# A change to a kernel

A Trainium2 kernel in raw Bass. Each change is traced through the code before it is run; then its result is given, and at the end why.

## The inputs

From the reference program:

~~~python
kernel_name = 'mk_lm_tower_d4_tok_ids256_r4_a9d2ee'
~~~

The reference program's inputs, by name, type and shape:

~~~text
x: int32 [16, 256]
L0_tok_emb: float32 [50257, 64]
L0_tok_W: float32 [64, 64, 9]
L0_tok_b: float32 [64]
L0_attn_Wq: float32 [64, 64]
L0_attn_Wkv: float32 [128, 64]
L0_attn_Wproj: float32 [64, 64]
L0_attn_bproj: float32 [64]
L0_ffn_route_id: int32 [64]
L0_ffn_Wi: float32 [128, 64]
L0_ffn_bi: float32 [128]
L0_ffn_Wr: float32 [2, 16, 128, 128]
L0_ffn_br: float32 [2, 16, 128]
L0_ffn_Ws: float32 [2, 1, 128, 128]
L0_ffn_bs: float32 [2, 1, 128]
L0_ffn_Wo: float32 [64, 128]
L0_ffn_bo: float32 [64]
L1_attn_Wq: float32 [64, 64]
L1_attn_bq: float32 [64]
L1_attn_Wk: float32 [64, 64]
L1_attn_bk: float32 [64]
L1_attn_Wv: float32 [64, 64]
L1_attn_bv: float32 [64]
L1_attn_Wl: float32 [64, 64]
L1_attn_bl: float32 [64]
L1_attn_gamma: float32 [64]
L1_attn_beta: float32 [64]
L1_ffn_gamma: float32 [64]
L1_ffn_beta: float32 [64]
L1_ffn_Wr: float32 [64, 8]
L1_ffn_br: float32 [8]
L1_ffn_W1: float32 [8, 64, 128]
L1_ffn_b1: float32 [8, 128]
L1_ffn_W2: float32 [8, 128, 64]
L1_ffn_b2: float32 [8, 64]
L2_attn_W_Q: float32 [256, 64]
L2_attn_W_K: float32 [64, 64]
L2_attn_W_V: float32 [64, 64]
L2_attn_wq: float32 [4, 64]
L2_attn_wk: float32 [64]
L2_attn_wv: float32 [64]
L2_attn_Wg0: float32 [64, 128]
L2_attn_bg0: float32 [64]
L2_attn_Wg1: float32 [64, 128]
L2_attn_bg1: float32 [64]
L2_attn_Wout: float32 [64, 128]
L2_attn_bout: float32 [64]
L2_ffn_router_w: float32 [8, 64]
L2_ffn_w1: float32 [8, 64, 64]
L2_ffn_b1: float32 [8, 64]
L2_ffn_w2: float32 [8, 64, 64]
L2_ffn_b2: float32 [8, 64]
L3_attn_h0: float32 [64, 64, 1]
L3_attn_numerators: float32 [2, 64, 64, 8]
L3_attn_denumerator: float32 [64, 64, 8]
L3_ffn_attention_mask: float32 [8, 1, 1, 1024]
L3_ffn_wr: float32 [64, 1]
L3_ffn_br: float32 [1]
L3_ffn_w1: float32 [64, 256]
L3_ffn_b1: float32 [256]
L3_ffn_w2: float32 [256, 64]
L3_ffn_b2: float32 [64]
~~~

## The kernel

This version passes the check below. Parts that the changes do not touch are left out, as marked.

~~~python
from contextlib import ExitStack
import concourse.bass as bass
from concourse import mybir
F32 = mybir.dt.float32
BF16 = mybir.dt.bfloat16
I32 = mybir.dt.int32
ALU = mybir.AluOpType
ACT = mybir.ActivationFunctionType
AX = mybir.AxisListType.X
P = 128
B, T, D = 16, 256, 64
CHUNKS = B // 2
U = T // P
G4 = 2 * U
CW = G4 * D
W = 4
ITERS = CHUNKS // W
# ... lines 18 to 23 left out
def bcast(ap, axis, n):
    ap = ap.unsqueeze(axis)
    shape = list(ap.shape)
    shape[axis] = n
    return ap.broadcast_to(shape)
# ... lines 29 to 42 left out
def staircase(engine, stages, depth, then=None):
# ... lines 44 to 57 left out
        nc.tensor.transpose(bank[:, 0:P], C["ident"], C["ident"])
class NormBuffers:
    def __init__(self, nc, ctx, prefix):
        def buf(name, shape):
            return ctx.enter_context(nc.sbuf_tensor(f"{prefix}_{name}", shape, F32))
        n = W * G4
        self.st = buf("halves", [P, n, 6])
        self.gap, self.mean, self.var, self.rstd = (buf(x, [P, n]) for x in ("gap", "mean", "var", "rstd"))
        self.xc, self.xn = buf("xc", [P, W, G4, D]), buf("xn", [P, W, G4, D])
class Norm:
    def __init__(self, nc, prefix, buffers):
        self.S = semaphores(nc, prefix, NORM_SEMAPHORES)
        self.st, self.gap, self.mean, self.var, self.rstd, self.xc, self.xn = (
            buffers.st, buffers.gap, buffers.mean, buffers.var, buffers.rstd, buffers.xc, buffers.xn)
        self.prepared, self.centre_only = False, False
        self.gain, self.eps = 1.0, EPS
def norm_stats(nc, v, S, x_of, N, it):
# ... lines 75 to 80 left out
    nc.vector.tensor_tensor(N.gap[:], mean_e, mean_o, ALU.subtract).then_inc(S["norm_sums"], 1)
    nc.vector.tensor_tensor(N.mean[:], mean_e, mean_o, ALU.add).then_inc(S["norm_sums"], 1)
# ... lines 83 to 85 left out
    nc.vector.tensor_scalar(N.mean[:], N.mean[:], 0.5, None, ALU.mult).then_inc(S["norm_scaled"], 1)
# ... lines 87 to 89 left out
def norm_rstd(nc, pool, S, C, N, it):
    pool.wait_ge(S["norm_var"], it + 1)
    nc.gpsimd.tensor_tensor(N.rstd[:], N.var[:], C.minus_half[:], ALU.pow).then_inc(S["norm_rstd"], 1)
def norm_centre(nc, v, S, x_of, N, xc):
    for w in range(W):
        nc.vector.tensor_tensor(xc[:, w], x_of(w), bcast(N.mean[:, w * G4:(w + 1) * G4], 2, D), ALU.subtract)\
            .then_inc(S["norm_centred"], 1)
def norm_apply(nc, v, S, x_of, N, xc, xn, it):
    norm_centre(nc, v, S, x_of, N, xc)
    for w in range(W):
        v.wait_ge(S["norm_centred"], it * W + w + 1)
# ... lines 101 to 113 stand in the diff
    norm_rstd(nc, pool, C.next_norm.S, C, C.next_norm, 0)
def token_convolution(nc, H, PS, C, dram):
    with ExitStack() as ctx:
        S = semaphores(nc, "tok",
                        "ids windows_read winT_low winT_high winT_ps0 winT_ps1 winT2_low winT2_high "
                        "tailT yT_ps yT y_ps h_new")
        sb = lambda name, shape, dt=F32: ctx.enter_context(nc.sbuf_tensor(name, shape, dt))
        ids = sb("tok_ids", [P, CHUNKS * G4], I32)
# ... lines 122 to 139 left out
        def _(pool):
            pool.wait_ge(S["ids"], 16)
            for it in range(ITERS):
                for w in range(W):
                    if it * W + w >= slots:
                        pool.wait_ge(S["windows_read"], it * W + w - slots + 1)
                    for g in range(G4):
                        at = (it * W + w) * G4 + g
                        nc.gpsimd.indirect_dma_start(
                            win[:, (it * W + w) % slots, g, :], None, dram["emb"],
                            bass.IndirectOffsetOnAxis(ap=ids[:, at:at + 1], axis=0)).then_inc(gathered[it * W + w], 16)
            prepare_next_rstd(nc, pool, C)
        @block.tensor
        def _(pe):
            ident = C["ident"]
            pe.wait_ge(C.sem("base"), C.count("base"))
            for it in range(ITERS):
                for r in range(KC // 2):
                    for w in range(W):
                        if r == 0:
                            pe.wait_ge(gathered[it * W + w], 16 * G4)
# ... lines 161 to 197 left out
        def _(act):
            with act.Fori(0, ITERS) as it:
                for w in range(W):
                    act.wait_ge(S["winT_ps0"], it * W + w + 1)
                    nc.scalar.copy(winT[:, w, 1, :], PS[w][:, 1, :]).then_inc(S["winT_high"], 1)
                for w in range(W):
                    act.wait_ge(S["winT_ps1"], it * W + w + 1)
                    nc.scalar.copy(winT[:, w, 3, :], PS[w][:, 1, :]).then_inc(S["winT2_high"], 1)
                for w in range(W):
                    act.wait_ge(S["windows_read"], it * W + w + 1)
                    nc.scalar.copy(tailT[:, w], PS[w][:, 0, 0:U * P]).then_inc(S["tailT"], 1)
                for w in range(W):
                    act.wait_ge(S["yT_ps"], it * W + w + 1)
                    nc.scalar.copy(yT[:, w, :], PS[w][:, 1, 0:U * P]).then_inc(S["yT"], 1)
# ... lines 212 to 232 left out
def linear_attention(nc, H, PS, C, dram):
    with ExitStack() as ctx:
        S = semaphores(nc, "lin",
                        "ones qk_ps neg expneg qk ctx_ps cm attn_ps den inv aT proj_ps proj h_new xT_ps xT v_ps "
                        "v1")
        sb = lambda name, shape, dt=F32: ctx.enter_context(nc.sbuf_tensor("lin_" + name, shape, dt))
        N, xc, xn = C.norm, C.norm.xc, C.norm.xn
# ... lines 240 to 249 left out
        hx = lambda it: (lambda w: groups(chunk_of(H, it, w)))
# ... lines 251 to 268 left out
        def _(v):
# ... lines 270 to 291 left out
            def invert(it, w):
                v.wait_ge(S["den"], it * W + w + 1)
                nc.vector.reciprocal(inv[:, w], num[:, w]).then_inc(S["inv"], 1)
# ... lines 295 to 335 left out
        def _(pe):
            ident = C["ident"]
# ... lines 338 to 384 left out
SEGS = 2 * T // SEG
RW = 2 * HID + 2
class Experts:
    def __init__(self, nc, ctx, dram):
# ... lines 389 to 394 left out
        self.bias = ctx.enter_context(nc.sbuf_tensor("rff_bias", [P, CHUNKS, 2, SEGS], F32))
# ... lines 396 to 414 left out
def routed_ffn(nc, H, PS, C, dram):
    with ExitStack() as ctx:
        S = semaphores(nc, "rff",
                        "h_new z0_ps z1_ps z0 z1 o_ps xT_ps xT hid_ps h0 h1 h2 oT_ps oT")
        sb = lambda name, shape, dt=F32: ctx.enter_context(nc.sbuf_tensor("rff_" + name, shape, dt))
        N, xc, xn = C.norm, C.norm.xc, C.norm.xn
        S.update(N.S)
        bias = C.experts.bias
# ... lines 423 to 427 left out
        hx = lambda it: (lambda w: groups(chunk_of(H, it, w)))
# ... lines 429 to 473 left out
        def _(act):
            act.wait_ge(C.sem("early"), C.count("early"))
            with act.Fori(0, ITERS) as it:
                for w in range(W):
                    act.wait_ge(S["xT_ps"], it * W + w + 1)
                    nc.scalar.copy(xT[:, w], PS[w][:, 0, 0:U * P]).then_inc(S["xT"], 1)
                for w in range(W):
                    act.wait_ge(S["hid_ps"], (it * W + w) * 2 + 2)
                    nc.scalar.activation(hT[0][:, w].rearrange("p (h n) -> p h n", h=2), PS[w][:, :, 0:T], ACT.Relu,
                                         bias=C["rff_bi"]).then_inc(S["h0"], 1)
                for w in range(W):
                    act.wait_ge(S["z0"], it * W + w + 1)
                    nc.scalar.activation(hT[1][:, w], hT[1][:, w], ACT.Relu).then_inc(S["h1"], 1)
                for w in range(W):
                    act.wait_ge(S["z1"], it * W + w + 1)
                    nc.scalar.activation(hT[2][:, w], hT[2][:, w], ACT.Relu).then_inc(S["h2"], 1)
# ... lines 490 to 494 left out
        def _(pe):
            ident = C["ident"]
            first = C["rff_wi"]
            pe.wait_ge(C.sem("early"), C.count("early"))
            for it in range(ITERS):
                for w in range(W):
                    pe.wait_ge(S["normed"], it * W + w + 1)
# ... lines 502 to 537 left out
def batchnorm_attention(nc, H, PS, C, dram):
    with ExitStack() as ctx:
        S = semaphores(nc, "bna",
                        "zeros h_plus_x bn_var bn_rstd v_ps v score_ps top bound probT_ps probT_low inv out_ps "
                        "scaled attn FT no_sum lower_sum halves aggregated sum1_ps sum1_moved sum2 sum2_ps spread_ps "
                        "bn_mean bn_gap bn_spread bn_gain centred y_ps h_new xT_ps xT qk_ps qk prob probT_high aT_ps aT attnT_ps y")
        sb = lambda name, shape, dt=F32: ctx.enter_context(nc.sbuf_tensor("bna_" + name, shape, dt))
        N, xc, xn = C.norm, C.norm.xc, C.norm.xn
# ... lines 546 to 552 left out
        prob = sb("prob", [P, W, 4, T])
        probT = sb("probT", [P, W, 2, 2 * T])
        aT = sb("aT", [P, W, T])
# ... lines 556 to 562 stand in the diff
        both = sb("both", [P, 2])
        mean, var, gain = sb("bn_mean", [P, 1]), sb("bn_var", [P, 1]), sb("bn_gain", [P, 1])
        gap, shift = sb("bn_gap", [P, 1]), sb("bn_shift", [P, 1])
        block = ctx.enter_context(nc.Block())
        hx = lambda it: (lambda w: groups(chunk_of(H, it, w)))
        TOKENS = B * T
        lower, upper = slice(0, D), slice(D, P)
        y_banks = [PS[0][:, 1, 0:CW], PS[1][:, 0, 0:CW], PS[1][:, 1, 0:CW]]
# ... lines 571 to 575 left out
        def _(pool):
            nc.gpsimd.memset(q[:], 0.0).then_inc(S["zeros"], 1)
            nc.gpsimd.memset(v[:], 0.0).then_inc(S["zeros"], 1)
            def add_x(it):
                for w in range(W):
                    pool.wait_ge(S["normed"], it * W + w + 1)
                    x = hx(it)(w)
                    nc.gpsimd.tensor_tensor(x, x, xn[:, w], ALU.add).then_inc(S["h_plus_x"], 1)
# ... lines 584 to 593 left out
        def _(vec):
            vec.wait_ge(S["zeros"], 2)
            vec.wait_ge(C.sem("early"), C.count("early"))
            def add_bv(it, w):
                vec.wait_ge(S["v_ps"], it * W + w + 1)
                ps = PS[w][:, 1, 0:CW].rearrange("p (u h f) -> p u h f", u=U, h=2)
# ... lines 600 to 614 left out
            def scale_rows(it, w):
                vec.wait_ge(S["inv"], it * W + w + 1)
                vec.wait_ge(S["out_ps"], it * W + w + 1)
                nc.vector.tensor_tensor(scaled[:, w].rearrange("p (u h) f -> p u h f", u=U),
                                        PS[w][:, 1, 0:CW].rearrange("p (u h f) -> p u h f", u=U, h=2),
                                        bcast(inv[:, w].rearrange("p (h u) -> p u h", h=2), 3, D), ALU.mult)\
                    .then_inc(S["scaled"], 1)
            def add_bl(it, w):
                vec.wait_ge(S["scaled"], it * W + w + 1)
                nc.vector.tensor_tensor(attn[:, w], scaled[:, w], bcast(C["bna_bl"], 1, G4), ALU.add)\
                    .then_inc(S["attn"], 1)
            def channel_sums(it, w):
                c, of = it * W + w, FT[:, bass.ds(it * (W * T) + w * T, T)]
                vec.wait_ge(S["FT"], c + 1)
# ... lines 629 to 635 stand in the diff
                      (6, channel_sums)]
            nc.vector.memset(running[:, 0:1], 0.0).then_inc(S["lower_sum"], 1)
            def then(it, ahead, n):
                if ahead and n == 4:
                    norm_stats(nc, vec, S, hx(it + 1), N, it + 1)
                if ahead and n == 5:
                    vec.wait_ge(S["h_plus_x"], it * W + W)
                    norm_apply(nc, vec, S, hx(it + 1), N, xc, xn, it + 1)
            if not N.prepared:
                norm_stats(nc, vec, S, hx(0), N, 0)
                norm_apply(nc, vec, S, hx(0), N, xc, xn, 0)
            staircase(vec, stages, 7, then)
# ... lines 648 to 654 stand in the diff
            vec.wait_ge(S["spread_ps"], 1)
            nc.vector.tensor_scalar(gap[:], PS[0][:, 0, 4:5], 0.5, None, ALU.mult).then_inc(S["bn_gap"], 1)
            nc.vector.tensor_scalar(var[:], PS[0][:, 0, 3:4], 0.5, EPS, ALU.mult, ALU.add).then_inc(S["bn_spread"], 1)
# ... lines 658 to 662 left out
            nc.vector.tensor_scalar(mean[:], PS[0][:, 0, 1:2], 1.0 / TOKENS, None, ALU.mult).then_inc(S["bn_mean"], 1)
            vec.wait_ge(S["bn_mean"], 1)
            nc.vector.tensor_tensor(shift[:], shift[:], mean[:], ALU.subtract).then_inc(S["bn_mean"], 1)
# ... lines 666 to 678 left out
            for c in range(CHUNKS):
                at = slice(c * CW, (c + 1) * CW)
                vec.wait_ge(S["y_ps"], c + 1)
                nc.vector.tensor_tensor(H[:, at], H[:, at], y_banks[c % 3], ALU.add).then_inc(S["h_new"], 1)
# ... lines 683 to 689 left out
        def _(act):
            act.wait_ge(S["zeros"], 2)
            act.wait_ge(C.sem("early"), C.count("early"))
            def copy_xT(it, w):
                act.wait_ge(S["xT_ps"], it * W + w + 1)
                nc.scalar.copy(xT[:, w], PS[w][:, 0, 0:U * P]).then_inc(S["xT"], 1)
            def add_bqk(it, w):
                act.wait_ge(S["qk_ps"], it * W + w + 1)
                for half in range(2):
                    rows = slice(half * D, (half + 1) * D)
                    nc.scalar.activation(q[rows, w, half, :], PS[w][rows, 0, 0:T], ACT.Identity,
                                         bias=C["bna_bq"][rows, :])
# ... lines 702 to 710 left out
            def copy_probT(it, w):
                act.wait_ge(S["probT_ps"], it * W + w + 1)
                nc.scalar.copy(probT[:, w, 1, :], PS[w][:, 1, :]).then_inc(S["probT_high"], 1)
            def copy_aT(it, w):
                act.wait_ge(S["aT_ps"], it * W + w + 1)
                nc.scalar.copy(aT[:, w], PS[w][:, 0, 0:T]).then_inc(S["aT"], 1)
            def copy_FT(it, w):
                act.wait_ge(S["attnT_ps"], it * W + w + 1)
                nc.scalar.copy(FT[:, bass.ds(it * (W * T) + w * T, T)], PS[w][:, 0, 0:T]).then_inc(S["FT"], 1)
            stages = [(6, copy_FT), (4, copy_aT), (3, copy_probT), (2, exponentials), (1, add_bqk), (0, copy_xT)]
# ... lines 721 to 737 stand in the diff
            pe.wait_ge(C.sem("base"), C.count("base"))
            pe.wait_ge(C.sem("early"), C.count("early"))
            def turn_x(it, w):
                pe.wait_ge(S["normed"], it * W + w + 1)
                if later(it):
                    pe.wait_ge(S["FT"], it * W + (w + 1 - W))
                for u in range(U):
                    ins = nc.tensor.transpose(PS[w][:, 0, u * P:(u + 1) * P],
                                              xn[:, w, 2 * u:2 * u + 2, :].rearrange("p g f -> p (g f)"), ident)
# ... lines 747 to 797 left out
            halves = C["bna_halves"].rearrange("p (k n) -> p k n", k=3)
            def spectra(s):
                for k in range(2):
                    C.filter.transform(pe, C, s, k, [PS[2 + k][:, c, :] for c in range(2)])
            pe.wait_ge(S["FT"], CHUNKS)
# ... lines 803 to 807 left out
            nc.tensor.matmul(PS[0][:, 0, 1:2], halves[upper, 1, :], total1[upper, :], start=True, stop=True)\
                .then_inc(S["sum2_ps"], 1)
            pe.wait_ge(S["aggregated"], 1)
            nc.tensor.matmul(PS[0][:, 0, 2:4], halves[:, 0, :], both[:], start=True, stop=True)
            nc.tensor.matmul(PS[0][:, 0, 4:5], halves[:, 2, :], both[:, 0:1], start=True, stop=True)\
                .then_inc(S["spread_ps"], 1)
            spectra(1)
            for c in range(CHUNKS):
                pe.wait_ge(S["y"], c + 1)
                if c >= 3:
# ... lines 818 to 827 stand in the diff
PAIR = 2 * T
NP = CHUNKS // 2
class GateBuffers:
    def __init__(self, sb):
        small, wide = [P, W * G4], [P, W * G4, E8]
# ... lines 833 to 838 left out
        self.nc, self.v, self.S, self.t = nc, v, S, t
# ... lines 840 to 870 left out
        self.stats, self.apply, self.turn, self.copy, self.logits, self.gate, self.parts, self.expand = (
            stats, apply, turn, copy, logits, gate, parts, expand)
# ... lines 873 to 876 left out
def gelu_moe(nc, H, PS, C, dram, pre, hid, again):
# ... lines 878 to 880 left out
    with ExitStack() as ctx:
        S = semaphores(nc, pre,
                       "y_ps h_plus_x h_new gw_read yT b2_split b2 logit_ps exp gate parts parts_zero identb "
                       "gT_ps gT gelu gate_ps gw sel xT_ps xT hid_ps")
        sb = lambda name, shape, dt=F32: ctx.enter_context(nc.sbuf_tensor(f"{pre}_{name}", shape, dt))
        N, xc, xn = C.norm, C.norm.xc, C.norm.xn
# ... lines 887 to 889 left out
        parts = sb("parts", [P, W * 2, D // (U * E8), U * E8], BF16)
# ... lines 891 to 893 left out
        identb = sb("identb", [P, P], BF16)
        b2b, b2r = sb("b2b", [P, PARTS, D], BF16), [sb(f"b2r{k}", [P, D]) for k in range(2)]
        g = sb("g", [P, 2, 2, PAIR])
# ... lines 897 to 903 stand in the diff
        pair_of = lambda ap, pair: ap[:, pair * PAIR:(pair + 1) * PAIR]
        banks = [PS[k // 2][:, k % 2, :] for k in range(2 * W)]
        hid_bank, gate_bank, y_bank, ahead_bank = banks[0:3], banks[3:5], banks[5:7], banks[7]
        ahead_logits = ahead_bank[:, 0:W * G4 * E8]
        lane = lambda half, n=D: slice(half * D, half * D + n)
        steps = [(pair, s) for pair in range(NP) for s in range(SL)]
        n_round = len(steps) // ITERS
        @block.sync
        def _(sp):
            C.load(sp, "win" if again else "rat")
        @block.gpsimd
        def _(pool):
            nc.gpsimd.memset(parts[:], 0.0).then_inc(S["parts_zero"], 1)
            def add_x(it):
                for w in range(W):
# ... lines 919 to 937 stand in the diff
            gating = Gating(nc, v, S, C["prio"], t)
            def gate_logits(it):
                v.wait_ge(S["logit_ps"], it + 1)
                gating.first(it, ahead_logits.rearrange("p (g e) -> p g e", e=E8), bcast(C[pre + "_br"], 1, W * G4))
            def split_gates(it):
                w = t.w[:].rearrange("p (n u) e -> p n (u e)", u=U)
                split(S["parts"], it * 5, w, [parts[:, :, k, :] for k in range(PARTS)], rest)
            def split(ready, n0, src, out, tmp):
                nc.vector.tensor_copy(out[0], src).then_inc(ready, 1)
                v.wait_ge(ready, n0 + 1)
                nc.vector.tensor_tensor(tmp[0][:], src, out[0], ALU.subtract).then_inc(ready, 1)
# ... lines 949 to 951 left out
                nc.vector.tensor_tensor(tmp[1][:], tmp[0][:], out[1], ALU.subtract).then_inc(ready, 1)
                v.wait_ge(ready, n0 + 4)
                nc.vector.tensor_copy(out[2], tmp[1][:]).then_inc(ready, 1)
            def expand(it, k):
                v.wait_ge(S["gT_ps"], it + 1)
                for w in (2 * k, 2 * k + 1):
                    c = it * W + w
                    nc.vector.tensor_tensor(gT[:, c * T:(c + 1) * T].rearrange("p (u q) -> p u q", u=U),
                                            bcast(ahead_bank[:, w * P:(w + 1) * P], 1, U),
                                            bcast(C["gmask"], 2, P), ALU.mult).then_inc(S["gT"], 1)
            def ahead(it, i):
# ... lines 963 to 969 stand in the diff
                    gating.second(it)
                if plan.gate[2] == i:
# ... lines 972 to 976 left out
            def add_output(pair):
                v.wait_ge(S["y_ps"], pair + 1)
                if not again:
                    v.wait_ge(S["h_plus_x"], 2 * pair + 2)
                x = pair_of(H, pair)
# ... lines 982 to 984 left out
            nc.vector.tensor_copy(identb[:], C["ident"]).then_inc(S["identb"], 1)
            v.wait_ge(S["parts_zero"], 1)
# ... lines 987 to 992 stand in the diff
            split_gates(0)
            for k in range(2):
                expand(0, k)
            for i, (pair, s) in enumerate(steps):
                for half in range(2):
# ... lines 998 to 1001 left out
                        v.wait_ge(S["gw_read"], i - 1)
                    nc.vector.tensor_tensor(gw[:, i % 2, half, :], g[:, i % 2, half, :], gate_bank[half], ALU.mult)\
# ... lines 1004 to 1020 stand in the diff
        def _(act):
            b1 = C[pre + "_b1"]
            def copy_x(it, k):
                act.wait_ge(S["xT_ps"], it * 2 + k + 1)
                out = pair_of(xT, it * 2 + k)
                if again:
                    ins = nc.scalar.activation(out, ahead_bank, ACT.Identity, bias=C[pre + "_beta"],
                                               scale=C[pre + "_gamma"])
                else:
                    ins = nc.scalar.copy(out, ahead_bank)
# ... lines 1031 to 1034 left out
            def copy_output(pair):
                act.wait_ge(S["gw_read"], (pair + 1) * SL)
                nc.scalar.copy(yT[:, pair % 2], y_bank[pair % 2]).then_inc(S["yT"], 1)
            act.wait_ge(C.sem(pre), C.count(pre))
# ... lines 1039 to 1051 stand in the diff
                    n = 2 * i + half + 1
                    act.wait_ge(S["hid_ps"], n)
                    if i >= 2:
# ... lines 1055 to 1063 stand in the diff
                if i < n_round:
                    for k in range(2):
                        if plan.copy[k] == i:
# ... lines 1067 to 1071 left out
        def _(pe):
            ident = C["ident"]
# ... lines 1074 to 1077 left out
            def turn_x(it, k):
                for w in (2 * k, 2 * k + 1):
                    pe.wait_ge(S["normed"], it * W + w + 1)
# ... lines 1081 to 1096 left out
            def turn_parts(it):
                pe.wait_ge(S["parts"], it * 5 + 5)
# ... lines 1099 to 1133 left out
            def turn_output(pair):
                pe.wait_ge(S["yT"], pair + 1)
                for k in range(2 * U):
                    ins = nc.tensor.transpose(y_bank[pair % 2][:, k * P:(k + 1) * P], yT[:, pair % 2, k * P:(k + 1) * P],
                                              ident)
                ins.then_inc(S["y_ps"], 1)
            pe.wait_ge(C.sem("base"), C.count("base"))
            pe.wait_ge(C.sem(pre), C.count(pre))
            def spectra(s):
# ... lines 1143 to 1162 stand in the diff
            pe.wait_ge(S["sel"], 1)
            pe.wait_ge(S["b2_split"], 5)
            gates(0)
            for i, (pair, s) in enumerate(steps):
                if i == n_round - 1:
# ... lines 1168 to 1206 left out
def window_attention(nc, H, PS, C, dram):
    with ExitStack() as ctx:
        S = semaphores(nc, "win",
                        "zeros kv_ms kv_rms ms rms roped v pv_ps0 pv_ps1 tables masks mixed_ps mixed squares kv_sums square_sums kv_rmsed rmsed "
                        "rope_terms qT_ps qT score_ps top shifted prob probT_ps probT inv O0 O1 "
                        "back_terms0 back_terms1 turned0 turned1 OT_ps OT y_ps biased h_new xT_ps xT kv_ps kv q_ps kT_ps kT")
        sb = lambda name, shape, dt=F32: ctx.enter_context(nc.sbuf_tensor("win_" + name, shape, dt))
        N, xc, xn = C.norm, C.norm.xc, C.norm.xn
# ... lines 1215 to 1244 left out
        x_of = lambda c: groups(H[:, c * CW:(c + 1) * CW])
# ... lines 1246 to 1304 left out
        def _(vec):
# ... lines 1306 to 1315 left out
            nc.vector.tensor_copy(identb[:], C["ident"]).then_inc(S["masks"], 1)
# ... lines 1317 to 1337 left out
            def scale_kv(c):
                vec.wait_ge(S["kv_rms"], c + 1)
                x = qkv[:, c % W, QG:].rearrange("p g h f -> p h g f")
                nc.vector.tensor_tensor(x, x, bcast(of_kv(rms[:, c % W]), 3, D), ALU.mult).then_inc(S["kv_rmsed"], 1)
            def scale_q(c):
                w = c % W
                vec.wait_ge(S["rms"], c + 1)
                nc.vector.tensor_tensor(qkv[:, w, 0:QG].rearrange("p g h f -> p h g f"),
                                        PS[w][:].rearrange("p h (g f) -> p h g f", f=D),
                                        bcast(of_q(rms[:, w]), 3, D), ALU.mult).then_inc(S["rmsed"], 1)
            def rotate(c):
# ... lines 1349 to 1352 left out
                nc.vector.tensor_tensor(a, x, bcast(cosw[:], 1, 2), ALU.mult).then_inc(S["rope_terms"], 1)
# ... lines 1354 to 1359 left out
            def row_tops(c):
# ... lines 1361 to 1366 left out
                nc.vector.tensor_tensor(e[:, c % 2].rearrange("p (h b) k -> p h b k", h=2), s, bcast(t, 3, SPAN),
                                        ALU.subtract).then_inc(S["shifted"], 1)
            def scale_rows(c, half):
# ... lines 1370 to 1375 left out
                nc.vector.tensor_tensor(O[:, c % 2, :, half].rearrange("p (i g) f -> p i g f", i=2), o[:, :, :, 0:D],
                                        bcast(r, 3, D), ALU.mult).then_inc(S["O0"] if half == 0 else S["O1"], 1)
# ... lines 1378 to 1383 left out
            def normalise(c):
# ... lines 1385 to 1389 left out
                nc.vector.tensor_tensor(xc[:, w], x_of(c), bcast(N.mean[:, at], 2, D), ALU.subtract)\
                    .then_inc(S["norm_centred"], 1)
                vec.wait_ge(S["norm_centred"], c + 1)
                vec.wait_ge(S["norm_rstd"], 2)
                nc.vector.tensor_tensor(xn[:, w], xc[:, w], bcast(N.rstd[:, at], 2, D), ALU.mult)\
                    .then_inc(S["normed"], 1)
            def then(n):
                if n == 62:
                    norm_stats(nc, vec, S, lambda w: x_of(W + w), N, 1)
                if n == 588:
                    vec.wait_ge(S["h_new"], W)
                    vec.wait_ge(S["xT_ps"], CHUNKS)
# ... lines 1402 to 1407 stand in the diff
            vec.wait_ge(S["h_new"], CHUNKS)
        @block.scalar
        def _(act):
            act.wait_ge(C.sem("win"), C.count("win"))
            act.wait_ge(S["zeros"], 5)
            def copy_xT(c):
                act.wait_ge(S["xT_ps"], c + 1)
                nc.scalar.copy(xT[:, c % W], PS[c % W][:, 0, 0:T]).then_inc(S["xT"], 1)
# ... lines 1416 to 1426 left out
            def copy_kT(c):
                act.wait_ge(S["kT_ps"], c + 1)
                nc.scalar.copy(kT[:, c % W, WIN:], PS[c % W][:, 0, 0:T]).then_inc(S["kT"], 1)
            def copy_qT(c):
                act.wait_ge(S["qT_ps"], c + 1)
                act.wait_ge(S["tables"], 3)
                for j in range(HEADS):
                    ins = nc.scalar.activation(
                        qT[:, c % 2, :, j, :].rearrange("p (u b) q -> p u b q", u=U),
                        PS[c % W][:, :, j * P:(j + 1) * P].rearrange("p u (b q) -> p u b q", q=BLK), ACT.Copy,
                        scale=wqk[:, j:j + 1])
# ... lines 1438 to 1454 left out
        def _(pe):
            ident = C["ident"]
            wq, wkv = C["win_qkv"][:, 0:HEADS * D], C["win_qkv"][:, HEADS * D:]
            pe.wait_ge(C.sem("win"), C.count("win"))
            def turn_x(c):
                w = c % W
                pe.wait_ge(S["normed"], c + 1)
# ... lines 1462 to 1489 left out
            def halves(ap):
# ... lines 1491 to 1583 left out
def gelu_moe_64(nc, H, PS, C, dram):
    gelu_moe(nc, H, PS, C, dram, "m2", 64, False)
ORDER = 8
TAPS = ORDER + 1
LT = T // 2
PAIRS = D // 2
# ... lines 1590 to 1595 stand in the diff
        self.ht = ctx.enter_context(nc.sbuf_tensor("rat_ht", [P, 2, D * D], F32))
        self.inv = work.enter_context(nc.sbuf_tensor("rat_inv", [P, STEPS, STEP], F32))
        self.taps = self.inv[:].rearrange("p s n -> p (s n)")
        self.raw = {}
# ... lines 1600 to 1602 left out
        self.made, self.moved = ([sem(f"{x}{k}") for k in range(2)] for x in ("made", "moved"))
    def hold(self, ctx, steps):
        raw = ctx.enter_context(self.nc.sbuf_tensor(f"rat_raw{steps[0]}", [P, len(steps), 2, 2, STEP], F32))
        for k, s in enumerate(steps):
            self.raw[s] = raw[:, k]
    def load(self, sp):
        sp.dma_start(self.taps, self.dram["rat_taps"]).then_inc(self.loaded, 16)
    def of(self, s):
        return self.ht[:, :, s * STEP:(s + 1) * STEP]
    def transform(self, pe, C, s, k, to):
# ... lines 1613 to 1615 left out
        if s:
            pe.wait_ge(self.moved[k], s)
        for c in range(2):
# ... lines 1619 to 1630 stand in the diff
        self.nc.scalar.activation(self.of(s), self.raw[s][:, 1], ACT.Square).then_inc(self.squared, 1)
    def ratio(self, pool, s, scratch):
        pool.wait_ge(self.moved[0], s + 1)
        pool.wait_ge(self.squared, s + 1)
        of = self.of(s)
        self.nc.gpsimd.tensor_tensor(self.inv[:, s], of[:, 0], of[:, 1], ALU.add).then_inc(self.power, 1)
        num, den = self.raw[s][:, 0], self.raw[s][:, 1]
        if s:
            pool.wait_ge(self.sums, 2 * s)
        self.nc.gpsimd.tensor_tensor(scratch, bcast(num[:, 1], 1, 2), den, ALU.mult).then_inc(self.terms, 1)
        pool.wait_ge(self.terms, 2 * s + 1)
        self.nc.gpsimd.tensor_tensor(den, bcast(num[:, 0], 1, 2), den, ALU.mult).then_inc(self.terms, 1)
        pool.wait_ge(self.power, s + 1)
        pool.wait_ge(self.terms, 2 * s + 2)
        self.nc.gpsimd.tensor_tensor(of[:, 0], den[:, 0], scratch[:, 1], ALU.add).then_inc(self.sums, 1)
        self.nc.gpsimd.tensor_tensor(of[:, 1], scratch[:, 0], den[:, 1], ALU.subtract).then_inc(self.sums, 1)
    def invert(self, v, n):
        s, k = n // 4, n % 4
        at = self.inv[:, s, k * P:(k + 1) * P]
        v.wait_ge(self.power, s + 1)
        self.nc.vector.reciprocal(at, at).then_inc(self.inverted, 1)
    def scale(self, pool, s):
        pool.wait_ge(self.inverted, 4 * s + 4)
        pool.wait_ge(self.sums, 2 * s + 2)
        self.nc.gpsimd.tensor_tensor(self.of(s), self.of(s), bcast(self.inv[:, s], 1, 2), ALU.mult).then_inc(self.ready, 1)
def rational_convolution(nc, H, PS, C, dram):
    with ExitStack() as ctx:
        S = semaphores(nc, "rat",
                        "zeros xf_ps xf_act xf_dve nyq nyq_done hf_ps bias hf_re hf_im ends prod_ps prod_even "
                        "prod_odd prodT_ps x1 Y out_ps h_new")
        sb = lambda name, shape, dt=F32: ctx.enter_context(nc.sbuf_tensor("rat_" + name, shape, dt))
        N, xc, xn = C.norm, C.norm.xc, C.norm.xn
# ... lines 1663 to 1674 left out
        bias = sb("bias", [P, PAIRS])
        banks = [PS[k // 2][:, k % 2, :] for k in range(2 * W)]
        block = ctx.enter_context(nc.Block())
        x_of = lambda c: groups(H[:, c * CW:(c + 1) * CW])
# ... lines 1679 to 1701 left out
        def _(v):
            v.wait_ge(C.sem("rat"), C.count("rat"))
            if not N.prepared:
                norm_stats(nc, v, S, x_of, N, 0)
# ... lines 1706 to 1719 stand in the diff
            norm_stats(nc, v, S, lambda w: x_of(W + w), N, 1)
            move_xf(1)
            for c in (W, W + 1):
# ... lines 1723 to 1726 left out
            signs = bcast(C["rat_signs"], 1, PAIRS)
# ... lines 1728 to 1744 left out
            for g in range(PAIRS // 2):
# ... lines 1746 to 1750 left out
                nc.vector.tensor_tensor(bias[:, two], im[:, :, 1, 0], level[:, two], ALU.add).then_inc(S["bias"], 1)
# ... lines 1752 to 1759 left out
            with v.Fori(0, LT // 8 // 8) as it:
                for r in range(4):
                    v.wait_ge(S["prod_ps"], it * 8 + 2 * r + 1)
                    nc.vector.tensor_copy(prod[:, :, bass.ds(it * 64 + 16 * r, 8)],
                                          banks[2 * r].rearrange("p (l n) -> p n l", l=8)).then_inc(S["prod_even"], 1)
# ... lines 1765 to 1781 left out
        def _(act):
            act.wait_ge(C.sem("rat"), C.count("rat"))
            def move_xf(c):
                act.wait_ge(S["xf_ps"], c + 1)
                copy_xf(nc.scalar.copy, c).then_inc(S["xf_act"], 1)
            def real_parts(g):
# ... lines 1788 to 1792 left out
                act.wait_ge(S["bias"], g + 1)
# ... lines 1794 to 1803 left out
            with act.Fori(0, LT // 8 // 8) as it:
                for r in range(4):
                    act.wait_ge(S["prod_ps"], it * 8 + 2 * r + 2)
                    nc.scalar.copy(prod[:, :, bass.ds(it * 64 + 16 * r + 8, 8)],
                                   banks[2 * r + 1].rearrange("p (l n) -> p n l", l=8)).then_inc(S["prod_odd"], 1)
# ... lines 1809 to 1816 left out
        def _(pe):
            ident = C["ident"]
# ... lines 1819 to 1900 left out
def depth_ffn(nc, H, PS, C, dram):
    with ExitStack() as ctx:
        S = semaphores(nc, "dep",
                        "stored h_plus_x wb own wn compared rank taken scale y_ps ys h_new xT_ps xT wb_ps hid0_ps "
                        "hid1_ps hid0 hid1 yT_ps yT")
        sb = lambda name, shape, dt=F32: ctx.enter_context(nc.sbuf_tensor("dep_" + name, shape, dt))
        N, xc, xn = C.norm, C.norm.xc, C.norm.xn
# ... lines 1908 to 1912 left out
        junk = sb("junk", [P, 2, 2, T])
        larger, equal = sb("larger", [P, W, 2 * U]), sb("equal", [P, W, 2 * U])
        scale = sb("scale", [P, W, 2 * U])
# ... lines 1916 to 1919 left out
        hx = lambda it: (lambda w: groups(chunk_of(H, it, w)))
# ... lines 1921 to 1932 left out
        def _(pool):
            def add_x(it):
                for w in range(W):
                    pool.wait_ge(S["normed"], it * W + w + 1)
                    x = hx(it)(w)
                    nc.gpsimd.tensor_tensor(x, x, xn[:, w], ALU.add).then_inc(S["h_plus_x"], 1)
# ... lines 1939 to 1952 left out
                    nc.vector.tensor_tensor(own[:, w], wb[:, w], bcast(C["ident"], 1, 2 * U), ALU.mult)\
# ... lines 1954 to 1977 left out
                nc.vector.tensor_tensor(scale[:], scale[:], wn[:], ALU.mult).then_inc(S["scale"], 1)
# ... lines 1979 to 2000 left out
        def _(act):
            act.wait_ge(C.sem("dep"), C.count("dep"))
            with act.Fori(0, ITERS) as it:
# ... lines 2004 to 2006 left out
                for w in range(W):
                    act.wait_ge(S["wb_ps"], it * W + w + 1)
                    nc.scalar.activation(wb[:, w].rearrange("p k q -> p (k q)"), PS[w][:, 1, :], ACT.Identity,
                                         bias=C["dep_br"]).then_inc(S["wb"], 1)
                for w in range(W):
                    for s in range(SLABS):
                        act.wait_ge(S["hid0_ps"] if s == 0 else S["hid1_ps"], it * W + w + 1)
                        nc.scalar.activation(hid[:, w, s, :], PS[w][:, s, :], ACT.Gelu_apprx_tanh,
                                             bias=C["dep_b1"][:, s:s + 1]).then_inc(S["hid0"] if s == 0 else S["hid1"], 1)
# ... lines 2016 to 2020 left out
        def _(pe):
            ident = C["ident"]
# ... lines 2023 to 2069 left out
def lay_out(np, x):
# ... lines 2071 to 2104 left out
    lower, upper = np.kron([[1], [0]], np.tile(eye, 2)), np.kron([[0], [1]], np.tile(eye, 2))
# ... lines 2106 to 2212 left out
        at, where = 0, {}
# ... lines 2214 to 2259 left out
def tower(nc, dram, layout, out):
    with ExitStack() as ctx:
        H = ctx.enter_context(nc.sbuf_tensor("H", [P, CHUNKS * CW], F32))
        PS = [ctx.enter_context(nc.psum_tensor(f"PS{w}", [P, 2, 512], F32)) for w in range(W)]
        C = Packed(nc, ctx, layout, dram)
        minus_half = ctx.enter_context(nc.sbuf_tensor("minus_half", [P, W * G4], F32))
        C.minus_half = minus_half
        const = ctx.enter_context(nc.semaphore("const"))
        C.out = out
# ... lines 2269 to 2288 left out
        twice = norms[stages.index(gelu_moe_128)]
        twice.gain, twice.eps = 1.0 + EPS, EPS * EPS
        for stage in stages:
            if stage is batchnorm_attention:
                filter_ctx = ctx.enter_context(ExitStack())
# ... lines 2294 to 2300 stand in the diff
            C.norm = norms[stages.index(stage)]
            C.next_norm = norms[(stages.index(stage) + 1) % len(stages)]
            with nc.cleanup_on_exit():
                stage(nc, H, PS, C, dram)
            if stage is routed_ffn:
                experts_ctx.close()
            if stage is gelu_moe_128:
                raw_ctx.close()
# ... lines 2309 to 2325 left out
~~~

## The check

Each version is built for the chip and then run in the instruction-level simulator with its race detector on. The run must end, and the outputs must be finite and agree with the reference within bounds. A version can fail by a data race, a semaphore race, a deadlock, NaN or inf, wrong values, a read of memory that it has not written, or a refusal by the build. The simulator fills memory that was never written with NaN and refuses most reads of bytes that still belong to an earlier tile.

## Change 1, to the kernel above

~~~diff
--- before.py
+++ after.py
@@ -101,13 +101,23 @@
         v.wait_ge(S["norm_rstd"], it + 1)
         nc.vector.tensor_tensor(xn[:, w], xc[:, w], bcast(N.rstd[:, w * G4:(w + 1) * G4], 2, D), ALU.mult)\
             .then_inc(S["normed"], 1)
-def prepare_next(nc, v, H, C, stats, apply):
+def norm_apply_fused(nc, v, S, x_of, N, xn, it):
+    v.wait_ge(S["norm_rstd"], it + 1)
+    for w in range(W):
+        for g in range(G4):
+            at = slice(w * G4 + g, w * G4 + g + 1)
+            ins = nc.vector.tensor_scalar(xn[:, w, g], x_of(w)[:, g, :], N.mean[:, at], N.rstd[:, at],
+                                          ALU.subtract, ALU.mult)
+        ins.then_inc(S["normed"], 1)
+def prepare_next(nc, v, H, C, stats, apply, fused=False):
     N, x_of = C.next_norm, lambda w: groups(chunk_of(H, 0, w))
     N.prepared = True
     if stats:
         norm_stats(nc, v, N.S, x_of, N, 0)
     if apply and N.centre_only:
         norm_centre(nc, v, N.S, x_of, N, N.xc)
+    elif apply and fused:
+        norm_apply_fused(nc, v, N.S, x_of, N, N.xn, 0)
     elif apply:
         norm_apply(nc, v, N.S, x_of, N, N.xc, N.xn, 0)
 def prepare_next_rstd(nc, pool, C):
@@ -556,7 +566,6 @@
         scaled = sb("scaled", [P, W, G4, D])
         attn = sb("attn", [P, W, G4, D])
         FT = sb("FT", [P, CHUNKS * T])
-        junk = sb("junk", [P, CHUNKS * T])
         running = sb("running", [D, CHUNKS + 1])
         total1, total2 = sb("total1", [P, 1]), sb("total2", [P, 1])
         halves_of = sb("halves_of", [P, CHUNKS, 6])
@@ -629,7 +638,7 @@
                 nc.vector.bn_stats(halves_of[:, bass.ds(c, 1), :].rearrange("p o k -> p (o k)"), of)\
                     .then_inc(S["halves"], 1)
                 vec.wait_ge(S["lower_sum"], c + 1)
-                nc.vector.tensor_scalar(junk[lower, bass.ds(it * (W * T) + w * T, T)], of[lower, :], 0.0,
+                nc.vector.tensor_scalar(of[lower, :], of[lower, :], 0.0,
                                         running[:, bass.ds(c, 1)], ALU.add, ALU.add,
                                         accum_out=running[:, bass.ds(c + 1, 1)]).then_inc(S["lower_sum"], 1)
             stages = [(5, scale_rows), (5, add_bl), (3, copy_probT), (2, row_tops), (2, bounds), (1, add_bv),
@@ -648,7 +657,7 @@
             vec.wait_ge(S["sum1_ps"], 1)
             nc.vector.tensor_copy(total2[:], PS[0][:, 0, 0:1]).then_inc(S["sum1_moved"], 1)
             vec.wait_ge(S["sum1_moved"], 1)
-            nc.vector.tensor_scalar(junk[upper, :], FT[upper, :], 0.0, total2[upper, :], ALU.add, ALU.add,
+            nc.vector.tensor_scalar(FT[upper, :], FT[upper, :], 0.0, total2[upper, :], ALU.add, ALU.add,
                                     accum_out=total1[upper, :]).then_inc(S["sum2"], 1)
             vec.wait_ge(S["halves"], CHUNKS)
             nc.vector.bn_aggr(both[:], halves_of[:]).then_inc(S["aggregated"], 1)
@@ -721,17 +730,18 @@
             staircase(act, stages, 7)
             def move_spectra(s):
                 for k in range(2):
-                    C.filter.move(act, s, k, [PS[2 + k][:]])
+                    C.filter.move(act, nc.scalar.copy, s, k, [PS[2 + k][:]])
             move_spectra(0)
             move_spectra(1)
             for c in range(CHUNKS):
                 at = slice(c * T, (c + 1) * T)
                 act.wait_ge(S["centred"], c + 1)
-                nc.scalar.activation(junk[:, at], FT[:, at], ACT.Relu, bias=C["bna_beta"]).then_inc(S["y"], 1)
+                nc.scalar.activation(FT[:, at], FT[:, at], ACT.Relu, bias=C["bna_beta"]).then_inc(S["y"], 1)
             C.filter.square(act, 0)
             move_spectra(2)
             C.filter.square(act, 1)
             move_spectra(3)
+            move_spectra(4)
         @block.tensor
         def _(pe):
             ident = C["ident"]
@@ -818,10 +828,10 @@
                     pe.wait_ge(S["h_new"], c - 2)
                 for u in range(U):
                     at = c * T + u * P
-                    ins = nc.tensor.transpose(y_banks[c % 3][:, u * P:(u + 1) * P], junk[:, at:at + P], ident)
+                    ins = nc.tensor.transpose(y_banks[c % 3][:, u * P:(u + 1) * P], FT[:, at:at + P], ident)
                 ins.then_inc(S["y_ps"], 1)
-            spectra(2)
-            spectra(3)
+            for s in range(2, EARLY_STEPS):
+                spectra(s)
 E8 = 8
 PARTS = 3
 PW = PARTS * U * E8
@@ -897,7 +907,7 @@
         gw = sb("gw", [P, 2, 2, PAIR])
         yT = sb("yT", [P, 2, PAIR])
         if again:
-            C.filter.hold(ctx, range(STEPS // 2, STEPS))
+            C.filter.hold(ctx, range(EARLY_STEPS, STEPS))
             scratch = sb("scratch", [P, 2, STEP])
         block = ctx.enter_context(nc.Block())
         hx = lambda it: (lambda w: groups(chunk_of(H, it, w)))
@@ -919,19 +929,29 @@
                     pool.wait_ge(S["normed"], it * W + w + 1)
                     x = hx(it)(w)
                     nc.gpsimd.tensor_tensor(x, x, xn[:, w], ALU.add).then_inc(S["h_plus_x"], 1)
-            for it in range(ITERS):
-                if it or not N.prepared:
-                    norm_rstd(nc, pool, S, C, N, it)
-                if not again:
-                    add_x(it)
-                    for s in range(STEPS // 2, 3 * STEPS // 4) if it else range(STEPS // 2):
-                        C.filter.scale(pool, s)
-                else:
-                    for s in range(3, STEPS) if it else range(3):
-                        C.filter.ratio(pool, s, scratch[:])
-            prepare_next_rstd(nc, pool, C)
-            if not again:
-                for s in range(3 * STEPS // 4, STEPS):
+            if not N.prepared:
+                norm_rstd(nc, pool, S, C, N, 0)
+            if again:
+                C.filter.ratio(pool, 0, scratch[:])
+                pool.wait_ge(S["parts"], 5)
+                C.filter.ratio(pool, 1, scratch[:])
+                norm_rstd(nc, pool, S, C, N, 1)
+                C.filter.ratio(pool, 2, scratch[:])
+                pool.wait_ge(S["parts"], 10)
+                for s in range(3, 6):
+                    C.filter.ratio(pool, s, scratch[:])
+                prepare_next_rstd(nc, pool, C)
+                for s in range(6, STEPS):
+                    C.filter.ratio(pool, s, scratch[:])
+            else:
+                add_x(0)
+                norm_rstd(nc, pool, S, C, N, 1)
+                add_x(1)
+                pool.wait_ge(S["parts"], 10)
+                for s in range(4):
+                    C.filter.scale(pool, s)
+                prepare_next_rstd(nc, pool, C)
+                for s in range(4, STEPS):
                     C.filter.scale(pool, s)
         @block.vector
         def _(v):
@@ -963,7 +983,7 @@
                 if plan.stats == i:
                     norm_stats(nc, v, S, hx(it), N, it)
                 if plan.apply == i:
-                    norm_apply(nc, v, S, hx(it), N, xc, xn, it)
+                    norm_apply_fused(nc, v, S, hx(it), N, xn, it)
                 if plan.gate[0] == i:
                     gate_logits(it)
                 if plan.gate[1] == i:
@@ -987,6 +1007,9 @@
             if not N.prepared:
                 norm_stats(nc, v, S, hx(0), N, 0)
                 norm_apply(nc, v, S, hx(0), N, xc, xn, 0)
+            if again:
+                for k in range(2):
+                    C.filter.move(v, nc.vector.tensor_copy, EARLY_STEPS, k, [banks[3 + 2 * k + c] for c in range(2)])
             gate_logits(0)
             gating.second(0)
             gating.weights(0)
@@ -1004,17 +1027,17 @@
                         .then_inc(S["gw"], 1)
                 if s == 2 and pair >= 1:
                     add_output(pair - 1)
-                if not again:
-                    C.filter.invert(v, 2 * STEPS + i)
-                elif i >= n_round:
+                if again and i >= n_round:
                     C.filter.invert(v, i - n_round)
+                elif not again and i in LATE_PIECES:
+                    C.filter.invert(v, 3 * STEPS + LATE_PIECES.index(i))
                 if i < n_round:
                     ahead(1, i)
                 elif i == n_round + plan.stats + SL // 2:
                     v.wait_ge(S["h_new"], 2)
                     prepare_next(nc, v, H, C, True, False)
                 elif i == n_round + plan.apply + SL // 2:
-                    prepare_next(nc, v, H, C, False, True)
+                    prepare_next(nc, v, H, C, False, True, True)
             add_output(NP - 1)
             v.wait_ge(S["h_new"], NP)
         @block.scalar
@@ -1039,13 +1062,12 @@
             nc.scalar.copy(sel[:], C[pre + "_sel"]).then_inc(S["sel"], 1)
             def move_spectra(s):
                 for k in range(2):
-                    C.filter.move(act, s, k, [banks[3 + 2 * k + c] for c in range(2)])
-            if again:
-                move_spectra(4)
+                    C.filter.move(act, nc.scalar.copy, s, k, [banks[3 + 2 * k + c] for c in range(2)])
             for k in range(2):
                 copy_x(0, k)
             if again:
-                move_spectra(5)
+                move_spectra(6)
+                move_spectra(7)
             exponentials(0)
             for i, (pair, s) in enumerate(steps):
                 for half in range(2):
@@ -1055,9 +1077,7 @@
                         act.wait_ge(S["gw"], n - 4)
                     nc.scalar.activation(g[:, i % 2, half, :], hid_bank[(n - 1) % 3], ACT.Gelu, bias=b1[:, s:s + 1])\
                         .then_inc(S["gelu"], 1)
-                if again and i < 2:
-                    move_spectra(6 + i)
-                elif again and 2 <= i < 8:
+                if again and 2 <= i < 8:
                     C.filter.square(act, i)
                 if s == 1 and pair >= 1:
                     copy_output(pair - 1)
@@ -1143,20 +1163,19 @@
                 for k in range(2):
                     C.filter.transform(pe, C, s, k, [banks[3 + 2 * k + c] for c in range(2)])
             if again:
-                spectra(4)
+                spectra(5)
             for k in range(2):
                 turn_x(0, k)
             if again:
-                spectra(5)
+                spectra(6)
             logits(0)
+            if again:
+                spectra(7)
             hidden(0)
             hidden(1)
-            if again:
-                spectra(6)
             pe.wait_ge(S["identb"], 1)
             turn_parts(0)
             if again:
-                spectra(7)
                 for k in range(2):
                     pe.wait_ge(C.filter.moved[k], STEPS)
             pe.wait_ge(S["gT"], W)
@@ -1402,6 +1421,8 @@
                     prepare_next(nc, vec, H, C, True, False)
                 if n == 634:
                     prepare_next(nc, vec, H, C, False, True)
+                if 580 <= n < 644 and n % 8 == 4:
+                    C.filter.invert(vec, 2 * STEPS + (n - 580) // 8)
             ladder([(0, normalise), (88, sum_kv_squares), (93, sum_q_squares), (109, scale_kv), (122, scale_q),
                     (136, rotate), (185, row_tops), (218, lambda c: scale_rows(c, 0)),
                     (231, lambda c: scale_rows(c, 1)), (281, add_output)], 57, then)
@@ -1590,6 +1611,8 @@
 STEP = 512
 QUAD = 32
 STEPS = D * D // STEP
+EARLY_STEPS = 5
+LATE_PIECES = (2, 3, 4, 8, 9, 10, 11, 12)
 class Filter:
     def __init__(self, nc, ctx, work, dram):
         self.nc, self.dram = nc, dram
@@ -1619,12 +1642,14 @@
             rows = slice((2 * k + c) * QUAD, (2 * k + c + 1) * QUAD)
             self.nc.tensor.matmul(to[c], C["rat_spectrum"][rows, :], self.taps[rows, s * STEP:(s + 1) * STEP],
                                   start=True, stop=True).then_inc(self.made[k], 1)
-    def move(self, act, s, k, parts):
-        act.wait_ge(self.made[k], 2 * s + 2)
+    def move(self, engine, copy, s, k, parts):
+        engine.wait_ge(self.made[k], 2 * s + 2)
+        if s:
+            engine.wait_ge(self.moved[k], s)
         raw = self.raw[s][:, k]
         n = 2 // len(parts)
         for j, ps in enumerate(parts):
-            ins = self.nc.scalar.copy(raw[:, j * n:(j + 1) * n], ps)
+            ins = copy(raw[:, j * n:(j + 1) * n], ps)
         ins.then_inc(self.moved[k], 1)
     def square(self, act, s):
         act.wait_ge(self.moved[1], s + 1)
@@ -1706,14 +1731,13 @@
                 norm_apply(nc, v, S, x_of, N, xc, xn, 0)
             def normalise(c):
                 w = c - W
-                at = slice(w * G4, (w + 1) * G4)
                 v.wait_ge(S["xf_ps"], w + 1)
-                nc.vector.tensor_tensor(xc[:, w], x_of(c), bcast(N.mean[:, at], 2, D), ALU.subtract)\
-                    .then_inc(S["norm_centred"], 1)
-                v.wait_ge(S["norm_centred"], c + 1)
                 v.wait_ge(S["norm_rstd"], 2)
-                nc.vector.tensor_tensor(xn[:, w], xc[:, w], bcast(N.rstd[:, at], 2, D), ALU.mult)\
-                    .then_inc(S["normed"], 1)
+                for g in range(G4):
+                    of = slice(w * G4 + g, w * G4 + g + 1)
+                    ins = nc.vector.tensor_scalar(xn[:, w, g], x_of(c)[:, g, :], N.mean[:, of], N.rstd[:, of],
+                                                  ALU.subtract, ALU.mult)
+                ins.then_inc(S["normed"], 1)
             def move_xf(c):
                 v.wait_ge(S["xf_ps"], c + 1)
                 copy_xf(nc.vector.tensor_copy, c).then_inc(S["xf_dve"], 1)
@@ -2294,7 +2318,7 @@
                 work_ctx = ctx.enter_context(ExitStack())
                 C.filter = Filter(nc, filter_ctx, work_ctx, dram)
                 raw_ctx = ctx.enter_context(ExitStack())
-                C.filter.hold(raw_ctx, range(0, STEPS // 2))
+                C.filter.hold(raw_ctx, range(0, EARLY_STEPS))
             if stage is token_convolution:
                 experts_ctx = ctx.enter_context(ExitStack())
                 C.experts = Experts(nc, experts_ctx, dram)
~~~

### Trace

1. The hunks, in order.
- New `norm_apply_fused`: one `tensor_scalar` per group into `xn`, with pointer scalars `N.mean` and `N.rstd`. It makes no `norm_centred` increment.
- `batchnorm_attention`: `junk` is removed. Both accumulating `tensor_scalar` ops write in place (`of[lower]`, `FT[upper]`). The Relu writes `FT` and the transposes read `FT`. Spectra step 4 moves here (PS[2], PS[3], `made`, `moved`).
- `gelu_moe`: `hold` covers steps 5 to 7 and the pool order is rewritten (`parts` 5 and 10, `ratio`, `scale`). The apply is fused, step 5 is moved by VectorE from banks 3 to 6, the `invert` indices change, ScalarE moves steps 6 and 7, and the PE order of `spectra` changes.
- `window_attention`: eight `invert` pieces are added.
- `Filter.move` takes an engine and waits `moved[k] >= s`.
- `rational_convolution.normalise` is fused.
- `tower`: `raw0` holds 5 steps.

2. In-place write in `channel_sums`. The lines run in this order on VectorE:
- `vec.wait_ge(S["FT"], c + 1)`
- `bn_stats(halves_of[c], of).then_inc(S["halves"], 1)`, which reads `FT[0:128, c*256:(c+1)*256]`
- `vec.wait_ge(S["lower_sum"], c + 1)`
- `tensor_scalar(of[lower, :], of[lower, :], 0.0, running[:, c], add, add, accum_out=running[:, c+1])`

Before the change, the main output went to `junk`. Now it writes `FT[0:64, c*256:(c+1)*256]`, the bytes that `bn_stats` has just been issued to read.

Does any wait order this write after that read? For c = 0, `lower_sum >= 1` is met by the `memset` of `running[:, 0:1]`, issued before the staircase. For c = 3 it is met by the `tensor_scalar` of chunk 2, and for c = 7 by that of chunk 6. Each of these was issued before the `bn_stats` of chunk c. The lines from `def channel_sums` to the write are all printed, and none waits on `halves`. The only printed wait on it is `vec.wait_ge(S["halves"], CHUNKS)`, after the loop.

The Trainium skill ("VectorE: DVE Perf Modes") warns that the drain after an op is a start-to-start gap and no visibility fence. It measures the read-after-write case, and for write-after-read the Trainium skill does not say. The kernel fences other same-engine overwrites with semaphores, such as `terms` in `ratio`. Queue order is therefore the only link here, and it is no wait for the read's completion. This is an unordered read and write of SBUF from c = 0.

3. Upper half. `tensor_scalar(FT[upper, :], FT[upper, :], ...)` writes `FT[64:128, 0:2048]` after `vec.wait_ge(S["sum1_moved"], 1)`. The `halves >= 8` wait comes one line later.

Are the eight `bn_stats` reads complete before this write? The chain is `sum1_moved`, then `sum1_ps`, then a matmul whose waits are left out. If that matmul waits `lower_sum >= 9`, it fences on the `tensor_scalar` of chunk 7, not on the increment of `bn_stats` itself. This is a second instance of the pattern in step 2, met later and less certain.

4. Values left in `FT`. `FT` is read again by the centring (left out) and by the Relu. The in-place ops carry `0.0` with `add`, and a second scalar (`running[:, c]` or `total2`) with `add`.

Is the main output `in + 0`, with the second scalar serving as the seed of the sum, or is it `in + 0 + running`? The chained use of `running[c]` into `running[c+1]` fits a seed. Whether the main output also takes it, the Trainium skill does not say. If it does, `FT` is corrupted after the statistics are taken and the outputs are wrong. That fault would surface only at the end of the run.

5. Relu in place. ScalarE waits `centred >= c + 1`, writes `FT[:, c*256:(c+1)*256]` and increments `y`. The PE waits `y >= c + 1` before the transposes of the same columns, which closes that read. The centring lines 666 to 678 are left out, so whether `centred` follows the last VectorE access of that chunk cannot be shown.

6. Spectra counts in `batchnorm_attention`. The PE issues `spectra(1)` and then steps 2, 3 and 4. Step 0 stands in lines left out. `made[k]` rises by 2 per step, so `move(4, k)` waits for 10 and `moved[k]` ends at 5. `transform` of step 4 waits `moved[k] >= 4` before it rewrites PS[2+k], so the bank is free. The new wait `moved[k] >= s` in `move` is met by ScalarE's own step s−1.

7. Step 5 on VectorE in the `again` stage. The PE's `spectra(5)` waits `moved >= 5`, already reached, and brings `made[k]` to 12. VectorE waits `made >= 12`, copies `banks[3]` and `banks[4]` for k = 0 and `banks[5]` and `banks[6]` for k = 1, and increments `moved` to 6. A PSUM source with an fp32 SBUF output is legal for `tensor_copy`.

`spectra(6)` waits for 6, and ScalarE's `move(6)` waits `made >= 14` and `moved >= 6`. The increments from the two engines are therefore ordered.

Is there a cycle? The PE runs `spectra(6)`, `logits(0)`, `spectra(7)`. ScalarE runs `copy_x`, `move(6)`, `move(7)`, `exponentials(0)`. `spectra(7)` needs `moved >= 7`, from `move(6)`, which needs only `spectra(6)`. VectorE's move precedes `gate_logits(0)`. No wait points backwards, and `moved >= 8` guards the reuse of `gate_bank` and `y_bank`.

8. `invert` indices. STEPS is 4096/512 = 8, giving 32 pieces.
- The `again` stage covers `i - n_round`. The old start of `2 * STEPS` implies pieces 0 to 15.
- The window hook fires at n = 580, 588, ..., 636, giving pieces 16 to 23. This holds only if `then` sees every such n, and `ladder` is left out.
- The `m2` stage gives pieces 24 to 31 at i = 2, 3, 4 and 8 to 12.

`scale(s)` waits `inverted >= 4s + 4`. Steps 4 and 5 need 20 and 24, and steps 6 and 7 need 28 and 32. All are reached if the sixteen steps of the old code remain.

9. Pool order. In `again`, `parts >= 10` needs `split_gates(1)`, which needs `norm_rstd(1)`, and the pool issues that earlier. `ratio(2)` needs `squared >= 3`, from ScalarE at i = 2, ahead of that point. `ratio(3..5)` need the squares at i = 3 to 5. The pool's `norm_rstd(1)` waits behind `ratio(0)` and `ratio(1)` only, whose squares come from the previous stage. No cycle shows in the printed lines.

10. Fused norm. `norm_rstd >= it + 1` follows `norm_var`, and the `mean` scaling is ordered inside `norm_stats` by lines left out. Both pointer scalars are fp32 and start at partition 0. `norm_centred` is skipped for it = 1 in `gelu_moe` and for chunks 4 to 7 in the rational stage, with no printed later wait. After a fused `prepare_next` in `again`, the window stage's `normalise` waits `norm_centred >= c + 1`. Whether `centre_only` is set for that norm, and from which c the ladder starts, is left out. A deadlock there is possible but cannot be shown.

11. Space. `raw0` grows by 8 KiB per partition while `junk` frees 8 KiB in `batchnorm_attention`. In the `again` stage the second hold shrinks from 32 KiB to 24 KiB, so both totals are unchanged.

12. Weighing. Step 2 is present on every schedule, stands wholly in printed lines, and is met at chunk 0 of `batchnorm_attention`, before the later stages. Step 3 follows it. The wrong values of step 4 would show only at the end, and the deadlock of step 10 rests on unseen lines. The forecast is a data race on `FT` between `bn_stats` and the in-place `tensor_scalar`.

Verdict before the run: it fails with a data race (chance of passing: 17 in 100).

### Result

The version failed with a data race.

~~~text
RaceCondition: Single-core race (core 0)
WRITE(bna_FT) without proper synchronization with prior op READ(bna_FT) which is DVE instruction #331, but this WRITE is only synchronized with DVE instructions through #327.
Prior Instruction I-2316 : DVE BNStats wait:S[bna_FT]>=1 out=[dt.float32@bna_halves_of_set:[[48, 128], [1, 6]]] in=[dt.float32@bna_FT_set:[[2048, 128], [1, 256]]]  update:S[bna_halves]++1
Current Instruction I-2318 : DVE TensorScalarPtr wait:S[bna_lower_sum]>=1 out=[dt.float32@bna_FT_set:[[2048, 64], [1, 256]], dt.float32@bna_running_set+1:[[9, 64], [1, 1]]] in=[dt.float32@bna_FT_set:[[2048, 64], [1, 256]], 0, dt.float32@bna_running_set:[[9, 64], [1, 1]]] op0=AluOpType.add reverse0=False op1=AluOpType.add reverse1=False apply_transpose=False is_tensor_scalar_addr=False is_scalar_tensor_tensor=False is_tensor_tensor_scan=False negate_second_output=False  update:S[bna_lower_sum]++1
~~~

## Trying a fix

Step 2 found this fault: I-2316 is the `bn_stats` read of `FT` and I-2318 the in-place write. At `bna_lower_sum` 1 that write is covered only through DVE #327, while the read is #331. The wait on `halves` for `c + 1` is missing.

~~~diff
--- before.py
+++ after.py
@@ -639,4 +639,5 @@
                     .then_inc(S["halves"], 1)
                 vec.wait_ge(S["lower_sum"], c + 1)
+                vec.wait_ge(S["halves"], c + 1)
                 nc.vector.tensor_scalar(of[lower, :], of[lower, :], 0.0,
                                         running[:, bass.ds(c, 1)], ALU.add, ALU.add,
~~~

Each `bn_stats` raises `halves` by one, so `c + 1` is reached by the instruction just issued and cannot deadlock. The wait for chunk 7 also covers all eight reads before `FT[upper]` is overwritten, which closes step 3. No space is added. The remaining risks are the main output of the accumulating op and the window stage, where `norm_centred` may stay below `c + 1` after a fused preparation; the second rests on unseen lines. Chance of passing: 66 in 100.

The patched version deadlocked.

~~~text
DeadlockException: Deadlock detected!
simulate(): machine quiescent with 50 timeline(s) still parked — deadlock:
  core 0 I-4501: parked on SemWait { wait: SyncWait { sync_type: semaphore, id: 208, ant_name: Some("win_v"), wait_mode: sem_ge_imm, wait_value: Some(3), wait_reg: None }, receive_overhead_ns: 0 }
  core 0 I-4552: parked on SemWait { wait: SyncWait { sync_type: semaphore, id: 231, ant_name: Some("win_O1"), wait_mode: sem_ge_imm, wait_value: Some(1), wait_reg: None }, receive_overhead_ns: 35 }
  core 0 I-4553: parked on DeviceAcquire { device: Engine { engine: Pool, component: WAIT_STAGE }, role: OTHER, parts: DeviceParts { mask: 65535, mode: 0 } }
  core 0 I-4554: parked on DeviceAcquire { device: Engine { engine: Pool, component: WAIT_STAGE }, role: OTHER, parts: DeviceParts { mask: 65535, mode: 0 } }
[cut]
~~~

### A second try, on top of the first

The race is gone and a deadlock that it hid now shows, the risk of step 10. The printed part of the message, which is cut, names `win_v` at 3 and `win_O1` at 1 but not the parked VectorE line. At a spacing of 57, `normalise(4)` falls at n = 228, after `scale_rows(0, 0)` at 218 and before `scale_rows(0, 1)` at 231, which raises `win_O1`. The change's fused `prepare_next` in the `again` stage adds nothing to `norm_centred`, where `norm_apply` added four. Chunk 4 raises it to 1 and waits for 5. That chunks 0 to 3 skip this body is likely, as its lines 1385 to 1389 are left out. The repair drops the dependence on those four increments. The fused form of the rational `normalise` does so, whichever way the norm was prepared.

~~~diff
--- before.py
+++ after.py
@@ -1408,10 +1408,10 @@
                 at = slice(w * G4, (w + 1) * G4)
                 vec.wait_ge(S["xT_ps"], w + 1)
-                nc.vector.tensor_tensor(xc[:, w], x_of(c), bcast(N.mean[:, at], 2, D), ALU.subtract)\
-                    .then_inc(S["norm_centred"], 1)
-                vec.wait_ge(S["norm_centred"], c + 1)
                 vec.wait_ge(S["norm_rstd"], 2)
-                nc.vector.tensor_tensor(xn[:, w], xc[:, w], bcast(N.rstd[:, at], 2, D), ALU.mult)\
-                    .then_inc(S["normed"], 1)
+                for g in range(G4):
+                    of = slice(w * G4 + g, w * G4 + g + 1)
+                    ins = nc.vector.tensor_scalar(xn[:, w, g], x_of(c)[:, g, :], N.mean[:, of], N.rstd[:, of],
+                                                  ALU.subtract, ALU.mult)
+                ins.then_inc(S["normed"], 1)
             def then(n):
                 if n == 62:
~~~

Window chunks 4 to 7 no longer wait on `norm_centred`, and `normed` still rises once per chunk, on the last group's write. The wait for `norm_rstd` at 2 also follows the scaled mean through `norm_var`. The arithmetic stays subtract, then multiply. The risks are a left-out guard of `xn` that relied on the old order, and a later fault in the window `invert` hooks or the `m2` stage, which this run did not reach. Chance of passing: 77 in 100.

The patched version passed the check.

The run confirms that both stops are gone; the patched version was not run on a chip. Both hunks cure and undo no line of the change. Chunks 4 to 7 give up centring before `norm_rstd` reaches 2. The second try guessed at left-out parts, among them the skip of chunks 0 to 3, and `ladder`, on which n = 228 rests. No run tested the window hunk alone. The printed part of the deadlock message does not name the parked VectorE line, so the cause of the deadlock is inferred from the code and from the pass.

## Why change 1 failed

The rule that decides the race comes from the message: an overwrite by a compute instruction needs a wait or an explicit drain that covers the earlier read, even on one engine. Before the change the output went to `junk`, so neither accumulating instruction wrote `FT`.

The second fault has its own rule. A wait on a count holds only while every path that leads to it makes the increments that the count includes. `norm_apply_fused` raises `normed` alone, and `prepare_next` in the `again` stage now takes it, while the window `normalise` still waited for `norm_centred >= c + 1`. Before the change, `norm_apply` made four of those increments, one per `w`. The rational `normalise` had been rewritten together with its preparation; the window one had not.

Harm from the race on a chip is unclear. The Trainium skill ("VectorE: DVE Perf Modes") measures stale reads after a write on this engine, which is the opposite order. The chip was not run.

The trace in hindsight. Step 2 decided the first result: it found no wait on `halves` and named the pair at chunk 0. Step 3 is false in calling the upper write a second instance of step 2. `sum1_moved >= 1` waits for a VectorE `tensor_copy` issued after all eight `bn_stats`, and the message counts a wait as covering the engine's instructions up through the one waited for. The first try's remark that its wait closes step 3 is therefore wrong too: that write was already ordered. Step 9 is false in one word: the pool's `norm_rstd(1)` waits not only behind `ratio(0)` and `ratio(1)` but also behind `parts >= 5`.

The doubt of step 4 is settled in the simulator for both halves: the patched version keeps both in-place writes and its outputs agree with the reference. Steps 3, 5, 8 and 10 rested on left-out lines. The deadlock that step 10 held possible was real: it showed once the race was mended, and the run passed once the window `normalise` no longer waited on `norm_centred`. Step 12 was right that the race would be met first.

To carry over. When a scratch output is dropped and an instruction writes its input in place, list the earlier readers of those bytes, those on the same engine too. Check that a wait or an explicit drain stands before the write which covers, directly or through another engine, each reader or, for a compute reader, a later compute instruction of that reader's engine. When a rewritten helper drops an increment, find each wait that counts it, in the stages that follow too.
